# A change to a kernel

A Trainium2 kernel in raw Bass. Each change is traced through the code before it is run; then its result is given, and at the end why.

## The inputs

From the reference program:

~~~python
kernel_name = 'mk_metaformer_d1_conv_nchw512_r4_11ce72'
~~~

The reference program's inputs, by name, type and shape:

~~~text
x: float32 [4, 128, 16, 16]
L0_conv_gamma: float32 [128]
L0_conv_beta: float32 [128]
L0_conv_Wqkv: float32 [384, 128]
L0_conv_bqkv: float32 [384]
L0_conv_Wproj: float32 [128, 128]
L0_conv_bproj: float32 [128]
L0_ffn_qidx: int32 [128, 128]
L0_ffn_scales: float32 [1024]
L0_ffn_W: float32 [128, 128]
~~~

## The kernel

This version passes the check below.

~~~python
from contextlib import ExitStack
import concourse.bass as bass
from concourse import mybir
ALU = mybir.AluOpType
ACT = mybir.ActivationFunctionType
AX_X = mybir.AxisListType.X
F32 = mybir.dt.float32
I32 = mybir.dt.int32
NF4 = [-1.0, -0.6961928009986877, -0.5250730514526367, -0.39491748809814453, -0.28444138169288635,
       -0.18477343022823334, -0.09105003625154495, 0.0, 0.07958029955625534, 0.16093020141124725,
       0.24611230194568634, 0.33791524171829224, 0.44070982933044434, 0.5626170039176941,
       0.7229568362236023, 1.0]
NF4_BLOCK = 16
EPS_CHANNEL = 1e-6
EPS_ATTN = 1e-5
EPS_FFN = 1e-5
def metaformer_kernel(nc, x, gamma, beta, wqkv, bqkv, wproj, bproj, qidx, scales, wffn, out):
    B, C, HH, WW = x.shape
    T = HH * WW
    NH = 8
    D = C // NH
    P = 128
    NT = T // P
    GH = 4
    R = P // GH
    NG = NH // GH
    NGRP = B * NG
    NB = B * NH
    NJ = T // R
    NE = 12
    L = B - 1
    assert C == P and NT == 2 and D == 16 and T == 256 and R == 2 * D and B == 4
    MROW = (D, 0)
    x_v = x.rearrange("b c h w -> b c (h w)")
    out_v = out.rearrange("b c h w -> b c (h w)")
    col = lambda v: v.rearrange("(c a) -> c a", a=1)
    with ExitStack() as ctx:
        def sb(name, shape, dt=F32):
            return ctx.enter_context(nc.sbuf_tensor(name, shape, dt))
        def pb(name, shape):
            return ctx.enter_context(nc.psum_tensor(name, shape, F32))
        def sem(name):
            return ctx.enter_context(nc.semaphore(name))
        xs = sb("xs", [P, B, T])
        xb = sb("xb", [P, B, T])
        ident, cmat, avg = sb("ident", [P, P]), sb("cmat", [P, P]), sb("avg", [P, P])
        gcol, bcol, bpcol = sb("gcol", [P, 1]), sb("bcol", [P, 1]), sb("bpcol", [P, 1])
        braw, bsum = sb("braw", [P, 3]), sb("bsum", [P, 3])
        mask, ones = sb("mask", [P, NG]), sb("ones", [P, NG])
        bpv = sb("bpv", [P, 1])
        Q, K, V = range(3)
        bqk = sb("bqk", [P, 2, NG])
        wqkv_n = sb("wqkv_n", [P, 3, C])
        wproj_n, wffn_n = sb("wproj_n", [P, C]), sb("wffn_n", [P, C])
        wqk_t = sb("wqk_t", [P, 2, C])
        wv_t = sb("wv_t", [P, C])
        wx_t = sb("wx_t", [P, 2, C])
        wproj_t, wffn_t = wx_t[:, 0, :], wx_t[:, 1, :]
        qidx_i, qidx_f = sb("qidx_i", [P, C], I32), sb("qidx_f", [P, C])
        scale_s = sb("scale_s", [P, C // NF4_BLOCK])
        pick = sb("pick", [P, len(NF4), C])
        lora_s = sb("lora_s", [P, C // NF4_BLOCK, NF4_BLOCK])
        w2_t, w2c_t = sb("w2_t", [P, C]), sb("w2c_t", [P, C])
        wl_t = sb("wl_t", [P, 2, C])
        eps1, eps2 = sb("eps1", [P, 1]), sb("eps2", [P, 1])
        sq1, ln1v, rs1 = sb("sq1", [P, B, T]), sb("ln1v", [P, B, T]), sb("rs1", [P, B, T])
        tc = sb("tc", [P, B, T])
        qt = sb("qt", [P, B, NG, T])
        kt = sb("kt", [P, B, NG, T])
        vp = sb("vp", [P, B, NT, NH, R])
        mx = sb("mx", [P, NB, NT])
        ex = sb("ex", [P, NE, NT, T])
        ob = sb("ob", [P, B, NG, NJ, R])
        rden = sb("rden", [P, B, NJ, NG])
        on = sb("on", [P, B, NJ, NG, D])
        ot = sb("ot", [P, B, T])
        x1c = sb("x1c", [P, B, T])
        sq2, ln2v, rs2 = sb("sq2", [P, B, T]), sb("ln2v", [P, B, T]), sb("rs2", [P, B, T])
        cen = sb("cen", [P, T])
        fr = sb("fr", [P, B, T])
        res = sb("res", [P, B, T])
        S0, S1, S2, E0, E1, OB, MA, MB = (pb(n, [P, 2 * T]) for n in ("S0", "S1", "S2", "E0", "E1", "OB", "MA", "MB"))
        x_in = [sem(f"x_in{b}") for b in range(B)]
        wqkv_in, affine_in, braw_in = sem("wqkv_in"), sem("affine_in"), sem("braw_in")
        wproj_in, wffn_in, nf4_in, bproj_in = sem("wproj_in"), sem("wffn_in"), sem("nf4_in"), sem("bproj_in")
        fill_ok, ident_ok, cmat_ok, eps_ok = sem("fill_ok"), sem("ident_ok"), sem("cmat_ok"), sem("eps_ok")
        vones_ok, mask_ok, bsum_ok, bqk_ok = sem("vones_ok"), sem("mask_ok"), sem("bsum_ok"), sem("bqk_ok")
        pe_bb, pe_bpv, bpv_ok, xb_ok = sem("pe_bb"), sem("pe_bpv"), sem("bpv_ok"), sem("xb_ok")
        nf4_step, lora_ok = sem("nf4_step"), sem("lora_ok")
        pe_w, wqk_ok, wv_ok, pe_w2, w2_ok, pe_wx, wx_ok = (
            sem(n) for n in ("pe_w", "wqk_ok", "wv_ok", "pe_w2", "w2_ok", "pe_wx", "wx_ok"))
        pe_w2c, w2c_ok, pe_wl, wl_ok = (sem(n) for n in ("pe_w2c", "w2c_ok", "pe_wl", "wl_ok"))
        pe_c1, sq1_ok, pe_v1, ln1_ok, rs1_ok, tc_ok = (
            sem(n) for n in ("pe_c1", "sq1_ok", "pe_v1", "ln1_ok", "rs1_ok", "tc_ok"))
        pe_k, pe_q, k_ok, k1_ok, q_ok, pe_v, v_ok = (
            sem(n) for n in ("pe_k", "pe_q", "k_ok", "k1_ok", "q_ok", "pe_v", "v_ok"))
        pe_max, max_ok = sem("pe_max"), sem("max_ok")
        m_in = [sem(f"m_in{g}") for g in range(NGRP)]
        pe_s, ex_ok, pe_av, ob_ok = sem("pe_s"), sem("ex_ok"), sem("pe_av"), sem("ob_ok")
        rden_ok, on_ok, ot_ok = sem("rden_ok"), sem("on_ok"), sem("ot_ok")
        pe_x1, x1_ok, pe_c2, sq2_ok, pe_v2, ln2_ok, rs2_ok = (
            sem(n) for n in ("pe_x1", "x1_ok", "pe_c2", "sq2_ok", "pe_v2", "ln2_ok", "rs2_ok"))
        pe_f, fr_ok, res_ok, stored = (sem(n) for n in ("pe_f", "fr_ok", "res_ok", "stored"))
        cen_ok, late_sq = sem("cen_ok"), sem("late_sq")
        (last_ex, last_av, last_ob, last_rden, last_on, last_ot, last_c2, last_sq, last_v2, last_ln, last_rs,
         last_x1, last_x1c, last_f, last_fr, last_res) = (sem("last_" + n) for n in (
             "ex", "av", "ob", "rden", "on", "ot", "c2", "sq", "v2", "ln", "rs", "x1", "x1c", "f", "fr", "res"))
        UNITS = (NB - 2 * GH) // 2
        FIRST_LATE = NB - 2 * GH
        def max_heads(u):
            return (2 * GH + 2 * u, 2 * GH + 2 * u + 1)
        def exp_heads(u):
            g, r = divmod(u, 2)
            return (GH * g + 2, GH * g + 3) if r == 0 else (GH * g, GH * g + 1)
        EXP_ORDER = [v for u in range(UNITS) for v in exp_heads(u)] + list(range(FIRST_LATE, NB))
        EXP_AT = {v: n for n, v in enumerate(EXP_ORDER)}
        def max_bank(v):
            return (S0, S1, S2, OB)[v % GH] if v < 2 * GH else (S0, S1, S2)[(v - 2 * GH) % 3]
        def max_before(v):
            return v - GH if v < 2 * GH + 3 else v - 3
        def exp_bank(n):
            return (E0, E1)[n % 2] if n < FIRST_LATE else (S0, E0, E1, S1, S2, S0, E0, E1)[n - FIRST_LATE]
        CENTER1, VAR1 = (None, None, None, 0), (None, None, None, 1)
        KQ, VAL = (None, None, 1, 3), (None, 2, 4, 9)
        DIVIDE, PROJ = (5, 8), (6, 9)
        CENTER2, VAR2, GATE = (7, 10), (8, 11), (9,)
        W2, W2C, WL = 5, 7, 11
        LATE_G, LATE_B = NGRP - 3, L - 1
        def av_at(u):
            g, r = divmod(u - 2, 2)
            return g if r == 0 and 0 <= g < LATE_G else None
        def due(units, u):
            return units.index(u) if u in units else None
        def front(b):
            return (E0, E1, E0, OB)[b]
        LA, LX, LG = (OB, E0), (S1, S2), (S0, E1)
        def x1_bank(b):
            return S1 if b == LATE_B else MB
        block = ctx.enter_context(nc.Block())
        @block.sync
        def _(sp):
            sp.dma_start(xs[:, 0, :], x_v[0]).then_inc(x_in[0], 16)
            sp.dma_start(wqkv_n[:, :, :], wqkv.rearrange("(a p) c -> p a c", p=P)).then_inc(wqkv_in, 16)
            sp.dma_start(xs[:, 1, :], x_v[1]).then_inc(x_in[1], 16)
            with nc.allow_non_contiguous_dma(reason="small vectors, one element per partition"):
                for part in (Q, K, V):
                    sp.dma_start(braw[:, part:part + 1],
                                 bqkv.rearrange("(h p d a) -> p h d a", h=NH, p=3, a=1)[part]).then_inc(braw_in, 16)
            sp.dma_start(xs[:, 2, :], x_v[2]).then_inc(x_in[2], 16)
            sp.dma_start(wproj_n[:, :], wproj).then_inc(wproj_in, 16)
            sp.dma_start(wffn_n[:, :], wffn).then_inc(wffn_in, 16)
            sp.dma_start(qidx_i[:, :], qidx).then_inc(nf4_in, 16)
            sp.dma_start(scale_s[:, :], scales.rearrange("(o j) -> o j", o=P)).then_inc(nf4_in, 16)
            sp.dma_start(xs[:, 3, :], x_v[3]).then_inc(x_in[3], 16)
            with nc.allow_non_contiguous_dma(reason="the maxima, one element per partition, into rows"):
                for v in range(NB):
                    g, i = divmod(v, GH)
                    b, gi = divmod(g, NG)
                    row = R * i + MROW[gi]
                    sp.wait_ge(max_ok, v + 1)
                    sp.dma_start(qt[row:row + 1, b, gi, :], mx[:, v, :]).then_inc(m_in[g], 16)
            for b in range(L):
                sp.wait_ge(res_ok, b + 1)
                sp.dma_start(out_v[b], res[:, b, :]).then_inc(stored, 16)
            for t in range(NT):
                sp.wait_ge(last_res, t + 1)
                sp.dma_start(out_v[L][:, t * P:(t + 1) * P], res[:, L, t * P:(t + 1) * P]).then_inc(stored, 16)
            sp.wait_ge(stored, 16 * (L + NT))
        @block.gpsimd
        def _(pool):
            pool.wait_ge(fill_ok, 1)
            pool.affine_select(out=cmat[:, :], in_=cmat[:, :], compare_op=ALU.not_equal, fill=1.0 - 1.0 / C, base=0,
                               pattern=[[-1, P]], channel_multiplier=1).then_inc(cmat_ok, 1)
            pool.wait_ge(fill_ok, 2)
            pool.affine_select(out=ident[:, :], in_=ident[:, :], compare_op=ALU.not_equal, fill=1.0, base=0,
                               pattern=[[-1, P]], channel_multiplier=1).then_inc(ident_ok, 1)
            with nc.allow_non_contiguous_dma(reason="small vectors, one element per partition"):
                pool.dma_start(bpcol[:, :], col(bproj)).then_inc(bproj_in, 16)
            pool.memset(vp[:, :, :, :, D:R].rearrange("p b t h r -> p (b t h) r"), 1.0).then_inc(vones_ok, 1)
            pool.wait_ge(nf4_in, 32)
            pool.tensor_copy(qidx_f[:, :], qidx_i[:, :]).then_inc(nf4_step, 1)
            pool.wait_ge(nf4_step, 1)
            for k, value in enumerate(NF4):
                pool.tensor_scalar(pick[:, k, :], qidx_f[:, :], float(k), value, ALU.is_equal, ALU.mult).then_inc(nf4_step, 1)
            pool.wait_ge(bpv_ok, 1)
            for b in range(B):
                pool.wait_ge(x_in[b], 16)
                pool.tensor_scalar(xb[:, b, :], xs[:, b, :], bpv[:, 0:1], None, ALU.add).then_inc(xb_ok, 1)
            n, half = 1 + len(NF4), len(NF4) // 2
            while half:
                pool.wait_ge(nf4_step, n)
                pool.tensor_tensor(pick[:, 0:half, :], pick[:, 0:half, :], pick[:, half:2 * half, :], ALU.add).then_inc(nf4_step, 1)
                n, half = n + 1, half // 2
            pool.wait_ge(nf4_step, n)
            pool.tensor_tensor(lora_s[:, :, :], pick[:, 0, :].rearrange("o (j k) -> o j k", k=NF4_BLOCK),
                               scale_s[:, :].unsqueeze(2).to_broadcast([P, C // NF4_BLOCK, NF4_BLOCK]),
                               ALU.mult).then_inc(lora_ok, 1)
            for b in range(L):
                pool.wait_ge(fr_ok, b + 1)
                pool.tensor_tensor(res[:, b, :], fr[:, b, :], x1c[:, b, :], ALU.add).then_inc(res_ok, 1)
        @block.scalar
        def _(act):
            act.preload_act_table_set("natural_log_exp_and_others")
            with nc.allow_non_contiguous_dma(reason="small vectors, one element per partition"):
                act.dma_start(gcol[:, :], col(gamma)).then_inc(affine_in, 16)
                act.dma_start(bcol[:, :], col(beta)).then_inc(affine_in, 16)
            act.wait_ge(eps_ok, 2)
            def square1(b):
                act.wait_ge(pe_c1, b + 1)
                act.activation(sq1[:, b, :], front(b)[:, 0:T], ACT.Square).then_inc(sq1_ok, 1)
            def rstd1(b):
                act.wait_ge(pe_v1, b + 1)
                act.activation(ln1v[:, b, :], front(b)[:, T:2 * T], ACT.Ln, bias=eps1[:, 0:1], scale=1.0 + EPS_ATTN).then_inc(ln1_ok, 1)
                act.wait_ge(ln1_ok, b + 1)
                act.activation(rs1[:, b, :], ln1v[:, b, :], ACT.Exp, scale=-0.5).then_inc(rs1_ok, 1)
            def keep_q(b):
                act.wait_ge(pe_q, b + 1)
                for gi in range(NG):
                    act.activation(qt[:, b, gi, :], MA[:, T:2 * T], ACT.Identity, bias=bqk[:, Q, gi:gi + 1],
                                   scale=mask[:, gi:gi + 1]).then_inc(q_ok, 1)
            def keep_k1():
                act.wait_ge(pe_k, 2)
                for gi in range(NG):
                    act.activation(kt[:, 1, gi, :], MB[:, 0:T], ACT.Identity, bias=bqk[:, K, gi:gi + 1],
                                   scale=mask[:, gi:gi + 1]).then_inc(k1_ok, 1)
            def keep_v(b):
                act.wait_ge(pe_v, b + 1)
                if b == 0:
                    act.wait_ge(vones_ok, 1)
                act.activation(vp[:, b, :, :, 0:D].rearrange("p t h d -> p (t h) d"),
                               MA[:, 0:T].rearrange("p (x d) -> p x d", d=D), ACT.Copy).then_inc(v_ok, 1)
            def exponential(v):
                n = EXP_AT[v]
                act.wait_ge(pe_s, n + 1)
                if v >= NE:
                    act.wait_ge(pe_av, (v - NE) // GH + 1)
                act.activation(ex[:, v % NE, :, :].rearrange("p t q -> p (t q)"), exp_bank(n)[:, :], ACT.Exp,
                               scale=float(D) ** -0.5).then_inc(ex_ok, 1)
            def exponential_half(v, h):
                n = EXP_AT[v]
                act.wait_ge(pe_s, n + 1)
                act.wait_ge(pe_av, (v - NE) // GH + 1)
                act.activation(ex[:, v % NE, :, h * P:(h + 1) * P],
                               exp_bank(n)[:, :].rearrange("p (t q) -> p t q", t=NT)[:, :, h * P:(h + 1) * P], ACT.Exp,
                               scale=float(D) ** -0.5).then_inc(last_ex, 1)
            def square2(b):
                act.wait_ge(pe_c2, b + 1)
                act.activation(sq2[:, b, :], MA[:, 0:T], ACT.Square).then_inc(sq2_ok, 1)
            def rstd2(b):
                act.wait_ge(pe_v2, b + 1)
                act.activation(ln2v[:, b, :], MA[:, T:2 * T], ACT.Ln, bias=eps2[:, 0:1]).then_inc(ln2_ok, 1)
                act.wait_ge(ln2_ok, b + 1)
                act.activation(rs2[:, b, :], ln2v[:, b, :], ACT.Exp, scale=-0.5).then_inc(rs2_ok, 1)
            square1(0)
            rstd1(0)
            square1(1)
            rstd1(1)
            act.wait_ge(bqk_ok, 2)
            keep_q(0)
            square1(2)
            rstd1(2)
            keep_q(1)
            keep_k1()
            act.wait_ge(pe_wx, 1)
            act.activation(wx_t[:, :, :].rearrange("c a o -> c (a o)"), E1[:, 0:T], ACT.Copy).then_inc(wx_ok, 1)
            keep_v(0)
            act.wait_ge(pe_bpv, 1)
            act.wait_ge(bproj_in, 16)
            act.activation(bpv[:, :], MA[:, 0:1], ACT.Identity, bias=bpcol[:, 0:1]).then_inc(bpv_ok, 1)
            for u in range(UNITS):
                for v in exp_heads(u):
                    exponential(v)
                b = due(VAL, u)
                if b is not None:
                    keep_v(b)
                b = due(CENTER1, u)
                if b is not None:
                    square1(b)
                b = due(VAR1, u)
                if b is not None:
                    rstd1(b)
                b = due(KQ, u)
                if b is not None:
                    keep_q(b)
                b = due(CENTER2, u)
                if b is not None:
                    square2(b)
                b = due(VAR2, u)
                if b is not None:
                    rstd2(b)
            for v in range(FIRST_LATE, FIRST_LATE + GH):
                exponential(v)
            for h in range(NT):
                for v in range(FIRST_LATE + GH, NB):
                    exponential_half(v, h)
            rstd2(2)
            def last_square(t):
                act.wait_ge(last_c2, t + 1)
                act.activation(sq2[:, L, t * P:(t + 1) * P], LX[t][:, 0:P], ACT.Square).then_inc(last_sq, 1)
            def last_log(t):
                act.wait_ge(last_v2, t + 1)
                act.activation(ln2v[:, L, t * P:(t + 1) * P], LX[t][:, T:T + P], ACT.Ln, bias=eps2[:, 0:1]).then_inc(last_ln, 1)
            def last_rstd(t):
                act.wait_ge(last_ln, t + 1)
                act.activation(rs2[:, L, t * P:(t + 1) * P], ln2v[:, L, t * P:(t + 1) * P], ACT.Exp, scale=-0.5).then_inc(last_rs, 1)
            last_square(0)
            last_log(0)
            last_square(1)
            last_rstd(0)
            last_log(1)
            last_rstd(1)
        @block.vector
        def _(dve):
            dve.memset(cmat[:, :], -1.0 / C).then_inc(fill_ok, 1)
            dve.memset(ident[:, :], 0.0).then_inc(fill_ok, 1)
            dve.memset(avg[:, :], 1.0 / C).then_inc(fill_ok, 1)
            dve.memset(eps1[:, :], EPS_ATTN * EPS_CHANNEL).then_inc(eps_ok, 1)
            dve.memset(eps2[:, :], EPS_FFN).then_inc(eps_ok, 1)
            dve.wait_ge(ident_ok, 1)
            dve.tensor_reduce(mask[:, :], ident[:, :].rearrange("p (i g d) -> p g i d", i=GH, g=NG), mybir.AxisListType.XY,
                              ALU.add).then_inc(mask_ok, 1)
            for gi in range(NG):
                dve.tensor_reduce(ones[:, gi:gi + 1], ident[:, MROW[gi]:P:R], AX_X, ALU.add).then_inc(mask_ok, 1)
            wt = S2[:, 0:3 * C].rearrange("c (h p d) -> c p h d", h=NH, p=3)
            dve.wait_ge(pe_w, 1)
            for part in (K, Q):
                dve.tensor_copy(wqk_t[:, part, :].rearrange("c (h d) -> c h d", d=D), wt[:, part]).then_inc(wqk_ok, 1)
            dve.tensor_copy(wv_t[:, :].rearrange("c (h d) -> c h d", d=D), wt[:, V]).then_inc(wv_ok, 1)
            def scale1(b):
                dve.wait_ge(rs1_ok, b + 1)
                if b == 0:
                    dve.wait_ge(affine_in, 32)
                dve.scalar_tensor_tensor(tc[:, b, :], front(b)[:, 0:T], gcol[:, 0:1], rs1[:, b, :],
                                         ALU.mult, ALU.mult).then_inc(tc_ok, 1)
            def keep_k(b):
                dve.wait_ge(pe_k, b + 1)
                for gi in range(NG):
                    dve.tensor_scalar(kt[:, b, gi, :], MB[:, 0:T], mask[:, gi:gi + 1], bqk[:, K, gi:gi + 1],
                                      ALU.mult, ALU.add).then_inc(k_ok, 1)
            def maximum(v):
                dve.wait_ge(pe_max, v + 1)
                dve.tensor_reduce(mx[:, v, :], max_bank(v)[:, :].rearrange("p (t k) -> p t k", t=NT),
                                  AX_X, ALU.max, negate=True).then_inc(max_ok, 1)
            def turn_o(g):
                b, gi = divmod(g, NG)
                dve.wait_ge(pe_av, g + 1)
                dve.transpose(ob[:, b, gi, :, :].rearrange("p j e -> p (j e)"),
                              OB[:, gi * T:(gi + 1) * T]).then_inc(ob_ok, 1)
            def divide(b):
                dve.wait_ge(ob_ok, NG * (b + 1))
                dve.reciprocal(rden[:, b, :, :], ob[:, b, :, :, D].rearrange("p g j -> p j g")).then_inc(rden_ok, 1)
                dve.wait_ge(rden_ok, b + 1)
                dve.tensor_tensor(on[:, b, :, :, :], ob[:, b, :, :, 0:D].rearrange("p g j d -> p j g d"),
                                  rden[:, b, :, :].unsqueeze(3).to_broadcast([P, NJ, NG, D]), ALU.mult).then_inc(on_ok, 1)
                dve.wait_ge(on_ok, b + 1)
                dve.transpose(ot[:, b, :], on[:, b, :, :, :].rearrange("p j g d -> p (j g d)")).then_inc(ot_ok, 1)
            def keep_x1(b):
                dve.wait_ge(pe_x1, b + 1)
                dve.wait_ge(xb_ok, b + 1)
                dve.tensor_tensor(x1c[:, b, :], x1_bank(b)[:, 0:T], xb[:, b, :], ALU.add).then_inc(x1_ok, 1)
            def scale2(b):
                dve.wait_ge(pe_f, b + 1)
                dve.wait_ge(rs2_ok, b + 1)
                dve.tensor_tensor(fr[:, b, :], MB[:, T:2 * T], rs2[:, b, :], ALU.mult).then_inc(fr_ok, 1)
            scale1(0)
            dve.wait_ge(pe_bb, 1)
            dve.wait_ge(braw_in, 48)
            dve.tensor_tensor(bsum[:, :], MB[:, 0:3], braw[:, :], ALU.add).then_inc(bsum_ok, 1)
            dve.wait_ge(bsum_ok, 1)
            dve.wait_ge(mask_ok, 3)
            dve.tensor_scalar(bqk[:, Q, :], mask[:, :], bsum[:, Q:Q + 1], None, ALU.mult).then_inc(bqk_ok, 1)
            dve.scalar_tensor_tensor(bqk[:, K, :], mask[:, :], bsum[:, K:K + 1], ones[:, :], ALU.mult, ALU.add).then_inc(bqk_ok, 1)
            dve.wait_ge(bqk_ok, 2)
            keep_k(0)
            scale1(1)
            for v in range(GH):
                maximum(v)
            scale1(2)
            for v in range(GH, 2 * GH):
                maximum(v)
            for u in range(UNITS):
                for v in max_heads(u):
                    maximum(v)
                b = due(KQ, u)
                if b is not None:
                    keep_k(b)
                b = due(VAR1, u)
                if b is not None:
                    scale1(b)
                g = av_at(u)
                if g is not None:
                    turn_o(g)
                if u == W2:
                    dve.wait_ge(pe_w2, 1)
                    dve.tensor_copy(w2_t[:, :], OB[:, 0:C]).then_inc(w2_ok, 1)
                b = due(DIVIDE, u)
                if b is not None:
                    divide(b)
                b = due(GATE, u)
                if b is not None:
                    scale2(b)
                b = due(PROJ, u)
                if b is not None:
                    keep_x1(b)
                if u == W2C:
                    dve.wait_ge(pe_w2c, 1)
                    dve.tensor_copy(w2c_t[:, :], OB[:, 0:C]).then_inc(w2c_ok, 1)
            dve.wait_ge(pe_wl, 1)
            dve.tensor_copy(wl_t[:, :, :].rearrange("c a o -> c (a o)"), OB[:, 0:T]).then_inc(wl_ok, 1)
            turn_o(LATE_G)
            divide(LATE_B)
            scale2(1)
            keep_x1(LATE_B)
            turn_o(LATE_G + 1)
            dve.wait_ge(pe_c2, LATE_B + 1)
            dve.tensor_copy(cen[:, :], MA[:, 0:T]).then_inc(cen_ok, 1)
            dve.wait_ge(cen_ok, 1)
            dve.tensor_tensor(sq2[:, LATE_B, :], cen[:, :], cen[:, :], ALU.mult).then_inc(late_sq, 1)
            H = NJ // NT
            for t in range(NT):
                j = slice(t * H, (t + 1) * H)
                dve.wait_ge(last_av, t + 1)
                dve.transpose(ob[:, L, 1, j, :].rearrange("p j e -> p (j e)"),
                              LA[t][:, 0:P]).then_inc(last_ob, 1)
                dve.wait_ge(last_ob, t + 1)
                dve.wait_ge(ob_ok, NGRP - 1)
                dve.reciprocal(rden[:, L, j, :], ob[:, L, :, j, D].rearrange("p g j -> p j g")).then_inc(last_rden, 1)
                dve.wait_ge(last_rden, t + 1)
                dve.tensor_tensor(on[:, L, j, :, :], ob[:, L, :, j, 0:D].rearrange("p g j d -> p j g d"),
                                  rden[:, L, j, :].unsqueeze(3).to_broadcast([P, H, NG, D]), ALU.mult).then_inc(last_on, 1)
                dve.wait_ge(last_on, t + 1)
                dve.transpose(ot[:, L, t * P:(t + 1) * P], on[:, L, j, :, :].rearrange("p j g d -> p (j g d)")).then_inc(last_ot, 1)
            scale2(2)
            for t in range(NT):
                dve.wait_ge(last_x1, t + 1)
                dve.tensor_tensor(x1c[:, L, t * P:(t + 1) * P], LG[t][:, 0:P], xb[:, L, t * P:(t + 1) * P],
                                  ALU.add).then_inc(last_x1c, 1)
                dve.wait_ge(last_f, t + 1)
                dve.wait_ge(last_rs, t + 1)
                dve.tensor_tensor(fr[:, L, t * P:(t + 1) * P], LG[t][:, T:T + P], rs2[:, L, t * P:(t + 1) * P],
                                  ALU.mult).then_inc(last_fr, 1)
                dve.wait_ge(last_fr, t + 1)
                dve.wait_ge(last_x1c, t + 1)
                dve.tensor_tensor(res[:, L, t * P:(t + 1) * P], fr[:, L, t * P:(t + 1) * P], x1c[:, L, t * P:(t + 1) * P],
                                  ALU.add).then_inc(last_res, 1)
        @block.tensor
        def _(pe):
            free = {}
            def take(bank, sem_, value):
                if bank.name in free:
                    pe.wait_ge(*free[bank.name])
                free[bank.name] = (sem_, value)
            def turn(dst, src):
                return pe.transpose(dst, src, ident[:, :])
            def keep_warm(n, dst):
                for _ in range(n):
                    turn(dst, ident[:, :])
            def center1(b):
                pe.wait_ge(x_in[b], 16)
                if b == L:
                    pe.wait_ge(max_ok, 2 * GH)
                take(front(b), tc_ok, b + 1)
                pe.matmul(front(b)[:, 0:T], cmat[:, :], xs[:, b, :], start=True, stop=True).then_inc(pe_c1, 1)
            def var1(b):
                pe.wait_ge(sq1_ok, b + 1)
                pe.matmul(front(b)[:, T:2 * T], avg[:, :], sq1[:, b, :], start=True, stop=True).then_inc(pe_v1, 1)
            def project_k(b):
                pe.wait_ge(tc_ok, b + 1)
                if b == 1:
                    take(MB, k1_ok, NG)
                else:
                    take(MB, k_ok, NG * max(b, 1))
                pe.matmul(MB[:, 0:T], wqk_t[:, K, :], tc[:, b, :], start=True, stop=True).then_inc(pe_k, 1)
            def project_q(b):
                take(MA, q_ok, NG * (b + 1))
                pe.matmul(MA[:, T:2 * T], wqk_t[:, Q, :], tc[:, b, :], start=True, stop=True).then_inc(pe_q, 1)
            def values_of(b):
                take(MA, v_ok, b + 1)
                for t in range(NT):
                    last = pe.matmul(MA[:, t * C:(t + 1) * C], tc[:, b, t * P:(t + 1) * P],
                                     wv_t[:, :], start=True, stop=True)
                last.then_inc(pe_v, 1)
            def score_max(v, t):
                g, i = divmod(v, GH)
                b, gi = divmod(g, NG)
                r, n = R * i, (D, R)[gi]
                if t == 0:
                    if v >= GH:
                        pe.wait_ge(max_ok, max_before(v) + 1)
                    if i == 0:
                        if b == 1:
                            pe.wait_ge(k1_ok, gi + 1)
                        else:
                            pe.wait_ge(k_ok, NG * max(b - 1, 0) + gi + 1)
                        pe.wait_ge(q_ok, g + 1)
                last = pe.matmul(max_bank(v)[:, t * T:(t + 1) * T], qt[r:r + n, b, gi, t:T:NT], kt[r:r + n, b, gi, :],
                                 start=True, stop=True)
                if t == NT - 1:
                    last.then_inc(pe_max, 1)
            def score_exp(v, t):
                g, i = divmod(v, GH)
                b, gi = divmod(g, NG)
                r, n = R * i, (D + 1, R)[gi]
                at = EXP_AT[v]
                if t == 0:
                    if at % GH == 0:
                        pe.wait_ge(m_in[g], 16 * GH)
                    if at == 0:
                        pe.wait_ge(tc_ok, 3)
                    elif at == 1:
                        pe.wait_ge(wx_ok, 1)
                    elif at < FIRST_LATE:
                        pe.wait_ge(ex_ok, at - 1)
                    elif at == FIRST_LATE:
                        pe.wait_ge(max_ok, NB - 2)
                    elif at < FIRST_LATE + 3:
                        pe.wait_ge(ex_ok, at - 2)
                    elif at < FIRST_LATE + 5:
                        pe.wait_ge(max_ok, NB + at - FIRST_LATE - 4)
                    else:
                        pe.wait_ge(ex_ok, at - 4)
                last = pe.matmul(exp_bank(at)[:, t * T:(t + 1) * T], kt[r:r + n, b, gi, t * P:(t + 1) * P],
                                 qt[r:r + n, b, gi, :], start=True, stop=True)
                if t == NT - 1:
                    last.then_inc(pe_s, 1)
            def weigh(g):
                b, gi = divmod(g, NG)
                pe.wait_ge(ex_ok, GH * (g + 1))
                pe.wait_ge(v_ok, b + 1)
                take(OB, ob_ok, g + 1)
                for t in range(NT):
                    for i in range(GH):
                        last = pe.matmul(OB[R * i:R * i + R, gi * T:(gi + 1) * T], vp[:, b, t, NG * i + gi, :],
                                         ex[:, (GH * g + i) % NE, t, :], start=(t == 0), stop=(t == NT - 1))
                last.then_inc(pe_av, 1)
            def weigh_last(h):
                q = slice(h * P, (h + 1) * P)
                pe.wait_ge(last_ex, GH * (h + 1))
                for t in range(NT):
                    for i in range(GH):
                        last = pe.matmul(LA[h][R * i:R * i + R, 0:P], vp[:, L, t, NG * i + 1, :],
                                         ex[:, (NB - GH + i) % NE, t, q], start=(t == 0), stop=(t == NT - 1))
                last.then_inc(last_av, 1)
            def project_o(b):
                pe.wait_ge(ot_ok, b + 1)
                if b == LATE_B:
                    pe.wait_ge(ex_ok, FIRST_LATE + GH)
                take(x1_bank(b), x1_ok, b + 1)
                pe.matmul(x1_bank(b)[:, 0:T], wproj_t, ot[:, b, :], start=True, stop=True).then_inc(pe_x1, 1)
            def center2(b):
                pe.wait_ge(x1_ok, b + 1)
                take(MA, *((late_sq, 1) if b == LATE_B else (sq2_ok, b + 1)))
                pe.matmul(MA[:, 0:T], cmat[:, :], x1c[:, b, :], start=True, stop=True).then_inc(pe_c2, 1)
            def var2(b):
                if b == LATE_B:
                    pe.wait_ge(late_sq, 1)
                else:
                    pe.wait_ge(sq2_ok, b + 1)
                take(MA, rs2_ok, b + 1)
                pe.matmul(MA[:, T:2 * T], avg[:, :], sq2[:, b, :], start=True, stop=True).then_inc(pe_v2, 1)
            def feed(b):
                take(MB, fr_ok, b + 1)
                pe.matmul(MB[:, T:2 * T], w2c_t[:, :], x1c[:, b, :], start=True, stop=True).then_inc(pe_f, 1)
            pe.wait_ge(cmat_ok, 1)
            pe.wait_ge(fill_ok, 3)
            pe.wait_ge(ident_ok, 1)
            keep_warm(9, S0[:, 0:P])
            center1(0)
            pe.wait_ge(wqkv_in, 16)
            take(S2, wv_ok, 1)
            for a in range(3):
                last = turn(S2[:, a * C:(a + 1) * C], wqkv_n[:, a, :])
            last.then_inc(pe_w, 1)
            var1(0)
            center1(1)
            keep_warm(4, S0[:, 0:P])
            pe.wait_ge(affine_in, 32)
            pe.wait_ge(wqk_ok, 2)
            pe.wait_ge(wv_ok, 1)
            take(MB, bsum_ok, 1)
            pe.matmul(MB[:, 0:1], wqk_t[:, Q, :], bcol[:, :], start=True, stop=True)
            pe.matmul(MB[:, 1:2], wqk_t[:, K, :], bcol[:, :], start=True, stop=True)
            pe.matmul(MB[:, 2:3], wv_t[:, :], bcol[:, :],
                      start=True, stop=True).then_inc(pe_bb, 1)
            var1(1)
            keep_warm(4, S0[:, 0:P])
            project_k(0)
            project_q(0)
            center1(2)
            for t in range(NT):
                for v in range(GH):
                    score_max(v, t)
            var1(2)
            project_k(1)
            project_q(1)
            pe.wait_ge(wproj_in, 16)
            pe.wait_ge(wffn_in, 16)
            take(E1, wx_ok, 1)
            turn(E1[:, 0:C], wproj_n[:, :])
            turn(E1[:, C:2 * C], wffn_n[:, :]).then_inc(pe_wx, 1)
            for t in range(NT):
                for v in (4, 5):
                    score_max(v, t)
            values_of(0)
            for t in range(NT):
                for v in (6, 7):
                    score_max(v, t)
            pe.wait_ge(wx_ok, 1)
            take(MA, bpv_ok, 1)
            pe.matmul(MA[:, 0:1], wproj_t, bsum[:, V:V + 1], start=True, stop=True).then_inc(pe_bpv, 1)
            for u in range(UNITS):
                for t in range(NT):
                    for v in max_heads(u):
                        score_max(v, t)
                    for v in exp_heads(u):
                        score_exp(v, t)
                g = av_at(u)
                if g is not None:
                    weigh(g)
                b = due(VAL, u)
                if b is not None:
                    values_of(b)
                b = due(CENTER1, u)
                if b is not None:
                    center1(b)
                b = due(VAR1, u)
                if b is not None:
                    var1(b)
                b = due(KQ, u)
                if b is not None:
                    project_k(b)
                    project_q(b)
                b = due(GATE, u)
                if b is not None:
                    feed(b)
                b = due(PROJ, u)
                if b is not None:
                    project_o(b)
                b = due(CENTER2, u)
                if b is not None:
                    center2(b)
                b = due(VAR2, u)
                if b is not None:
                    var2(b)
                if u == W2:
                    pe.wait_ge(lora_ok, 1)
                    take(OB, w2_ok, 1)
                    pe.matmul(OB[:, 0:C], lora_s[:, :, :].rearrange("o j k -> o (j k)"), wffn_t,
                              start=True, stop=True).then_inc(pe_w2, 1)
                if u == W2C:
                    pe.wait_ge(w2_ok, 1)
                    take(OB, w2c_ok, 1)
                    pe.matmul(OB[:, 0:C], cmat[:, :], w2_t[:, :], start=True, stop=True).then_inc(pe_w2c, 1)
                if u == WL:
                    pe.wait_ge(w2c_ok, 1)
                    take(OB, wl_ok, 1)
                    pe.matmul(OB[:, 0:C], wproj_n[:, :], cmat[:, :], start=True, stop=True)
                    pe.matmul(OB[:, C:2 * C], wproj_n[:, :], w2c_t[:, :], start=True, stop=True).then_inc(pe_wl, 1)
            for t in range(NT):
                for v in range(FIRST_LATE, FIRST_LATE + GH):
                    score_exp(v, t)
            weigh(LATE_G)
            feed(1)
            for t in range(NT):
                for v in range(FIRST_LATE + GH, NB):
                    score_exp(v, t)
            project_o(LATE_B)
            weigh(LATE_G + 1)
            center2(LATE_B)
            pe.wait_ge(xb_ok, B)
            take(OB, last_res, NT)
            feed(LATE_B)
            pe.wait_ge(ob_ok, NGRP - 1)
            weigh_last(0)
            var2(LATE_B)
            weigh_last(1)
            for t in range(NT):
                pe.matmul(LX[t][:, 0:P], cmat[:, :], xb[:, L, t * P:(t + 1) * P], start=True, stop=False)
            def last_center(t):
                pe.wait_ge(last_ot, t + 1)
                pe.matmul(LX[t][:, 0:P], wl_t[:, 0, :], ot[:, L, t * P:(t + 1) * P], start=False, stop=True).then_inc(last_c2, 1)
            def last_var(t):
                pe.wait_ge(last_sq, t + 1)
                pe.matmul(LX[t][:, T:T + P], avg[:, :], sq2[:, L, t * P:(t + 1) * P], start=True, stop=True).then_inc(last_v2, 1)
            def last_feed(t):
                pe.matmul(LG[t][:, T:T + P], wl_t[:, 1, :], ot[:, L, t * P:(t + 1) * P], start=False, stop=True).then_inc(last_f, 1)
            def last_project(t):
                pe.matmul(LG[t][:, 0:P], wproj_t, ot[:, L, t * P:(t + 1) * P], start=True, stop=True).then_inc(last_x1, 1)
            pe.wait_ge(wl_ok, 1)
            last_center(0)
            for t in range(NT):
                pe.matmul(LG[t][:, T:T + P], w2c_t[:, :], xb[:, L, t * P:(t + 1) * P], start=True, stop=False)
            last_var(0)
            last_center(1)
            last_feed(0)
            last_project(0)
            last_var(1)
            last_feed(1)
            last_project(1)
_INS = ['x', 'L0_conv_gamma', 'L0_conv_beta', 'L0_conv_Wqkv', 'L0_conv_bqkv', 'L0_conv_Wproj', 'L0_conv_bproj',
        'L0_ffn_qidx', 'L0_ffn_scales', 'L0_ffn_W']
def kernel(**inputs):
    import numpy as _np
    import concourse.bacc as _bacc
    from concourse import mybir as _mybir
    from concourse.bass_utils import run_bass_kernel_spmd as _run
    nc = _bacc.Bacc("TRN2", target_bir_lowering=False, num_devices=1)
    arrays, args = {}, []
    for name in _INS:
        a = _np.ascontiguousarray(inputs[name])
        arrays[f"in_{name}_dram"] = a
        args.append(nc.dram_tensor(f"in_{name}_dram", a.shape, _mybir.dt.from_np(a.dtype), kind="ExternalInput").ap())
    shape = inputs['x'].shape
    out = nc.dram_tensor("out_0_dram", shape, _mybir.dt.float32, kind="ExternalOutput").ap()
    metaformer_kernel(nc, *args, out)
    r = _run(nc, [arrays], core_ids=[0])
    return r.results[0]["out_0_dram"]
~~~

## The check

Each version is built for the chip and then run in the instruction-level simulator with its race detector on. The run must end, and the outputs must be finite and agree with the reference within bounds. A version can fail by a data race, a semaphore race, a deadlock, NaN or inf, wrong values, a read of memory that it has not written, or a refusal by the build. The simulator fills memory that was never written with NaN and refuses most reads of bytes that still belong to an earlier tile.

## Change 1, to the kernel above

~~~diff
--- before.py
+++ after.py
@@ -76,7 +76,6 @@
         ot = sb("ot", [P, B, T])
         x1c = sb("x1c", [P, B, T])
         sq2, ln2v, rs2 = sb("sq2", [P, B, T]), sb("ln2v", [P, B, T]), sb("rs2", [P, B, T])
-        cen = sb("cen", [P, T])
         fr = sb("fr", [P, B, T])
         res = sb("res", [P, B, T])
         S0, S1, S2, E0, E1, OB, MA, MB = (pb(n, [P, 2 * T]) for n in ("S0", "S1", "S2", "E0", "E1", "OB", "MA", "MB"))
@@ -101,7 +100,6 @@
         pe_x1, x1_ok, pe_c2, sq2_ok, pe_v2, ln2_ok, rs2_ok = (
             sem(n) for n in ("pe_x1", "x1_ok", "pe_c2", "sq2_ok", "pe_v2", "ln2_ok", "rs2_ok"))
         pe_f, fr_ok, res_ok, stored = (sem(n) for n in ("pe_f", "fr_ok", "res_ok", "stored"))
-        cen_ok, late_sq = sem("cen_ok"), sem("late_sq")
         (last_ex, last_av, last_ob, last_rden, last_on, last_ot, last_c2, last_sq, last_v2, last_ln, last_rs,
          last_x1, last_x1c, last_f, last_fr, last_res) = (sem("last_" + n) for n in (
              "ex", "av", "ob", "rden", "on", "ot", "c2", "sq", "v2", "ln", "rs", "x1", "x1c", "f", "fr", "res"))
@@ -133,7 +131,7 @@
             return units.index(u) if u in units else None
         def front(b):
             return (E0, E1, E0, OB)[b]
-        LA, LX, LG = (OB, E0), (S1, S2), (S0, E1)
+        LA, LX, LG = (S1, E0), (OB, S2), (S0, E1)
         def x1_bank(b):
             return S1 if b == LATE_B else MB
         block = ctx.enter_context(nc.Block())
@@ -293,7 +291,7 @@
             for h in range(NT):
                 for v in range(FIRST_LATE + GH, NB):
                     exponential_half(v, h)
-            rstd2(2)
+            square2(2)
             def last_square(t):
                 act.wait_ge(last_c2, t + 1)
                 act.activation(sq2[:, L, t * P:(t + 1) * P], LX[t][:, 0:P], ACT.Square).then_inc(last_sq, 1)
@@ -304,6 +302,7 @@
                 act.wait_ge(last_ln, t + 1)
                 act.activation(rs2[:, L, t * P:(t + 1) * P], ln2v[:, L, t * P:(t + 1) * P], ACT.Exp, scale=-0.5).then_inc(last_rs, 1)
             last_square(0)
+            rstd2(2)
             last_log(0)
             last_square(1)
             last_rstd(0)
@@ -412,10 +411,6 @@
             scale2(1)
             keep_x1(LATE_B)
             turn_o(LATE_G + 1)
-            dve.wait_ge(pe_c2, LATE_B + 1)
-            dve.tensor_copy(cen[:, :], MA[:, 0:T]).then_inc(cen_ok, 1)
-            dve.wait_ge(cen_ok, 1)
-            dve.tensor_tensor(sq2[:, LATE_B, :], cen[:, :], cen[:, :], ALU.mult).then_inc(late_sq, 1)
             H = NJ // NT
             for t in range(NT):
                 j = slice(t * H, (t + 1) * H)
@@ -430,7 +425,6 @@
                                   rden[:, L, j, :].unsqueeze(3).to_broadcast([P, H, NG, D]), ALU.mult).then_inc(last_on, 1)
                 dve.wait_ge(last_on, t + 1)
                 dve.transpose(ot[:, L, t * P:(t + 1) * P], on[:, L, j, :, :].rearrange("p j g d -> p (j g d)")).then_inc(last_ot, 1)
-            scale2(2)
             for t in range(NT):
                 dve.wait_ge(last_x1, t + 1)
                 dve.tensor_tensor(x1c[:, L, t * P:(t + 1) * P], LG[t][:, 0:P], xb[:, L, t * P:(t + 1) * P],
@@ -443,6 +437,8 @@
                 dve.wait_ge(last_x1c, t + 1)
                 dve.tensor_tensor(res[:, L, t * P:(t + 1) * P], fr[:, L, t * P:(t + 1) * P], x1c[:, L, t * P:(t + 1) * P],
                                   ALU.add).then_inc(last_res, 1)
+                if t == 0:
+                    scale2(2)
         @block.tensor
         def _(pe):
             free = {}
@@ -549,13 +545,10 @@
                 pe.matmul(x1_bank(b)[:, 0:T], wproj_t, ot[:, b, :], start=True, stop=True).then_inc(pe_x1, 1)
             def center2(b):
                 pe.wait_ge(x1_ok, b + 1)
-                take(MA, *((late_sq, 1) if b == LATE_B else (sq2_ok, b + 1)))
+                take(MA, sq2_ok, b + 1)
                 pe.matmul(MA[:, 0:T], cmat[:, :], x1c[:, b, :], start=True, stop=True).then_inc(pe_c2, 1)
             def var2(b):
-                if b == LATE_B:
-                    pe.wait_ge(late_sq, 1)
-                else:
-                    pe.wait_ge(sq2_ok, b + 1)
+                pe.wait_ge(sq2_ok, b + 1)
                 take(MA, rs2_ok, b + 1)
                 pe.matmul(MA[:, T:2 * T], avg[:, :], sq2[:, b, :], start=True, stop=True).then_inc(pe_v2, 1)
             def feed(b):
@@ -666,16 +659,15 @@
                     score_exp(v, t)
             project_o(LATE_B)
             weigh(LATE_G + 1)
+            pe.wait_ge(x1_ok, LATE_B + 1)
+            weigh_last(0)
             center2(LATE_B)
             pe.wait_ge(xb_ok, B)
             take(OB, last_res, NT)
-            feed(LATE_B)
-            pe.wait_ge(ob_ok, NGRP - 1)
-            weigh_last(0)
+            for t in range(NT):
+                pe.matmul(LX[t][:, 0:P], cmat[:, :], xb[:, L, t * P:(t + 1) * P], start=True, stop=False)
+            weigh_last(1)
             var2(LATE_B)
-            weigh_last(1)
-            for t in range(NT):
-                pe.matmul(LX[t][:, 0:P], cmat[:, :], xb[:, L, t * P:(t + 1) * P], start=True, stop=False)
             def last_center(t):
                 pe.wait_ge(last_ot, t + 1)
                 pe.matmul(LX[t][:, 0:P], wl_t[:, 0, :], ot[:, L, t * P:(t + 1) * P], start=False, stop=True).then_inc(last_c2, 1)
@@ -697,6 +689,7 @@
             last_var(1)
             last_feed(1)
             last_project(1)
+            feed(LATE_B)
 _INS = ['x', 'L0_conv_gamma', 'L0_conv_beta', 'L0_conv_Wqkv', 'L0_conv_bqkv', 'L0_conv_Wproj', 'L0_conv_bproj',
         'L0_ffn_qidx', 'L0_ffn_scales', 'L0_ffn_W']
 def kernel(**inputs):
~~~

### Trace

1. The hunks in order.
 - `cen`, `cen_ok` and `late_sq` are removed.
 - `LA` goes from (OB, E0) to (S1, E0), and `LX` from (S1, S2) to (OB, S2). `LG` stays (S0, E1).
 - Scalar: `square2(2)` replaces `rstd2(2)` after the half exponentials, and `rstd2(2)` moves behind `last_square(0)`.
 - Vector: the `cen` copy and multiply go, and `scale2(2)` moves into the last loop after t == 0.
 - Tensor: `center2` and `var2` use `sq2_ok` for every b. The tail is now `wait x1_ok 3`, `weigh_last(0)`, `center2(2)`, `wait xb_ok`, `take(OB, last_res, NT)`, the two `LX` openers, `weigh_last(1)`, `var2(2)`. `feed(2)` comes last, and `pe.wait_ge(ob_ok, NGRP - 1)` is gone.

2. Constants: B=4, NG=2, NGRP=8, NB=32, UNITS=12, FIRST_LATE=24, LATE_G=5, LATE_B=2, L=3. `turn_o(5)` reads OB[:, T:2T], `turn_o(6)` reads OB[:, 0:T], and `ob_ok` reaches 7 after `turn_o(6)`. Remaining names: no line still uses `cen`, `cen_ok` or `late_sq`.

3. Does `weigh_last(0)` in S1 meet earlier users? S1 held late exp n=27 (`exp_bank` index 3), head 27, read by `exponential(27)`, `ex_ok` 28. `project_o(2)` waits `ex_ok, FIRST_LATE + GH` = 28, then writes S1[:, 0:T]. `keep_x1(2)` reads it and raises `x1_ok` to 3. The new `pe.wait_ge(x1_ok, LATE_B + 1)` precedes `weigh_last(0)`. S1[:, 0:P] is then free. The seam closes here.

4. `weigh_last(0)` waits `last_ex` 4. Scalar order is four exponentials for 24..27, h=0 for 28..31 (`last_ex` 1..4), then h=1 (5..8). `last_ex` counts only these. Its inputs are ex slots (28+i)%12 = 4..7; the half writes wait `pe_av` (28-12)//4+1 = 5, as before. Heads 16..19 used those slots and group 4 is `pe_av` 5. Closed.

5. `weigh_last(1)` writes E0[:, 0:P]. E0's users among the late indices are n=25 and n=30 (list S0,E0,E1,S1,S2,S0,E0,E1). Head 30's halves are both read before `last_ex` reaches 8, and `weigh_last(1)` waits for 8. Vector's `LA[1]` read waits `last_av` 2. This bank is as it was.

6. Now OB as `LX[0]`. Opener t=0 writes OB[:, 0:P] with start=True, and `last_var(0)` writes OB[:, T:T+P]. Earlier OB users are `weigh(5)` in columns T:2T and `weigh(6)` in columns 0:T, read by `turn_o(5)` and `turn_o(6)`. What orders the opener after `turn_o(6)`? The `ob_ok` 7 wait was removed, so `take` must supply it. `weigh(6)` called `take(OB, ob_ok, 7)`, leaving free[OB] = (ob_ok, 7). `take(OB, last_res, NT)` then emits `pe.wait_ge(ob_ok, 7)` before registering, and it stands ahead of the openers. That line closes it. Nobody calls `take(OB)` later, so `last_res` is never waited on by the tensor queue.

7. Opener t=1 writes S2[:, 0:P]. S2's last reader is exp n=28, head 28, both halves. In Scalar order the h=1 half of head 28 is `last_ex` 5. Before the change `weigh_last(1)`, with its wait of 8, came ahead of the openers. Now the openers come before `weigh_last(1)`, after only `weigh_last(0)`, which waits `last_ex` 4. Do other waits in between cover `last_ex` 5? `center2(2)` does `wait x1_ok 3` and `take(MA, ...)`, emitting free[MA]. Predecessors on MA: CENTER2 holds b=0 at u=7 and b=1 at u=10, VAR2 b=0 at 8 and b=1 at 11, VAL b=3 at 9, so the last take is `var2(1)`, (rs2_ok, 2). Scalar produced that inside unit 11, before the late exponentials. `xb_ok` 4 comes from GpSimd, and `ob_ok` 7 from Vector.

8. Does `ob_ok` 7 imply `last_ex` 5? `turn_o(6)` waits `pe_av` 7, i.e. `weigh(6)`, which waits `ex_ok` 28. That stops at heads 24..27, before any half exponential. Vector ahead of it: `scale2(1)` needs `rs2_ok` 2, `keep_x1(2)` needs `pe_x1` 3. None depends on `last_ex`. The tensor queue itself waited on nothing that carries `last_ex` 5: `score_exp(31)` at=31 waits `ex_ok` 27. So no edge covers the h=1 read of head 28.

9. Test the overlap of bytes. `exponential_half(28, 1)` reads S2 viewed as (t q), columns t*256 + 128..255, that is 128:256 and 384:512. The opener for t=1 writes `LX[1][:, 0:P]`, columns 0:128 of S2. Byte ranges are disjoint; the h=0 read (columns 0:128 and 256:384) is covered by `last_ex` 4. But both are the same bank and quadrants. The Trainium skill's PSUM page states that two engines on the same bank × quadrant at once raise `PSUM_COLLISION`, disjoint columns included. The form counted here is a bank conflict within a data race.

10. Is the pair close in time? After `last_ex` 4 the Scalar queue goes straight to `exponential_half(28, 1)`, a read of 256 elements per partition. Tensor must first run 8 matmuls of 128 columns, then `center2(2)` with 256 fp32 columns, then opener 0, before opener 1. By the ScalarE page the half activation costs about 186 ns + 213 ns or a little more. Eight fp32 matmuls plus `center2` plus opener 0 probably take longer in time, so a physical collision is doubtful, yet nothing orders them. Whether the detector reports an unordered bank pair or only a simultaneous one decides the matter.

11. Compare orders in the passing code. `feed` there writes MB[:, T:2T] for b=1 while `keep_k` reads are long past; `var2` writes MA's upper half after `sq2_ok`. `weigh(6)` in OB[:, 0:T] waits through `take` for `ob_ok` 6, `turn_o(5)` of the other half. Passing code thus puts a wait between engines sharing a bank even for disjoint columns.

12. Other tail places. `square2(2)` waits `pe_c2` 3; `sq2_ok` goes 3; `var2(2)` waits it. `rstd2(2)` needs `pe_v2` 3. `last_square(0)` sits before it and needs `last_center(0)`, whose `last_ot` 1 needs `last_av` 1 and Vector only, and `wl_ok`. `var2(2)` precedes `last_center(0)` and needs only `square2(2)`. No cycle.

13. Vector: after t=0's `last_res`, `scale2(2)` waits `pe_f` 3 from the final `feed(2)`. `last_project(1)`, `last_feed(1)` and `last_var(1)` need `last_sq` 2 and `last_ot` 2, done before the loop. `feed(2)` calls `take(MB, fr_ok, 3)`, emitting (fr_ok, 2), met by `scale2(1)`. LG E1: head 31 h=1 is covered by `last_ex` 8. Accumulation in OB: `last_center(0)` continues columns 0:P before `last_var(0)` starts T:T+P, so bits hold; S2 likewise. Vector's LA[0] read of S1 meets no later write.

14. The fault met first would be opener 1 on S2 against `exponential_half(28, 1)`, unordered in one bank with disjoint bytes. Every other move closes, OB through the emitted `ob_ok` 7. The forecast leans to a race report over a pass, with doubt because the bytes differ and the tensor work ahead likely delays the write.

Verdict before the run: it fails with a data race (chance of passing: 42 in 100).

### Result

The version failed with a data race.

~~~text
PsumBankConflict: PSUM bank conflict (core 0): PE WRITE(S2) and the earlier Activation READ(S2) both use PSUM bank 2, partitions 0-31, and nothing orders them: the earlier instruction is Activation instruction #69 and engine PE is only synchronized with Activation instructions through #68.
Prior Instruction I-353 : ACT Activation wait:S[pe_av]>=5 out=[dt.float32@ex_set+2176:[[6144, 128], [256, 2], [1, 128]]] in=[dt.float32@S2_set+128:[[512, 128], [256, 2], [1, 128]], 0, 0.25, 0] func=ActivationFunctionType.Exp  update:S[last_ex]++1
Current Instruction I-1005 :  PE Matmult out=[dt.float32@S2_set:[[512, 128], [1, 128]]] in=[dt.float32@xb_set+896:[[1024, 128], [1, 128]], dt.float32@cmat_set:[[128, 128], [1, 128]]] start_tensor_calc=True stop_tensor_calc=False tile_size=(128, 128) tile_position=(0, 0) 
~~~

## Trying a fix

Steps 7 to 10 found this. I-353 reads `S2_set+128`: it is `exponential_half(28, 1)`, Activation #69. I-1005 is the t == 1 opener, writing S2[:, 0:P]. `last_ex` 4 covers only #68; the opener needs `last_ex` 5, waited for there to keep the new order.

~~~diff
--- before.py
+++ after.py
@@ -666,4 +666,5 @@
             take(OB, last_res, NT)
             for t in range(NT):
+                pe.wait_ge(last_ex, GH + t)
                 pe.matmul(LX[t][:, 0:P], cmat[:, :], xb[:, L, t * P:(t + 1) * P], start=True, stop=False)
             weigh_last(1)
~~~

At t == 1 the wait is for `last_ex` 5, raised by the very read named, so S2 is free of Scalar before the opener. At t == 0 the wait for 4 is already met. Scalar reaches 5 without anything later from Tensor, so no cycle arises, and later increments follow the counted ones on one engine. S0, E0 and E1 remain behind `last_ex` 8. A hidden fault in the moved tail is the remaining risk; none shows in OB, MA or MB. Chance of passing: 93 in 100.

The patched version passed the check.

The run confirms the forecast: the patched version passed the check; it was not run on a chip. The patch cures the fault. Its wait at t == 0 is already met by `weigh_last(0)`, and the one at t == 1 asks for exactly `last_ex` 5. It gives up only the overlap of the second opener with `exponential_half(28, 1)`, and both openers stay ahead of `weigh_last(1)`. No other printed place needs the same mend.

## Why change 1 failed

The deciding rule, from the PSUM page of the Trainium skill, is that two engines on one bank and quadrant need an order even at disjoint columns. Before the change `weigh_last(1)` stood ahead of both openers, and its `pe.wait_ge(last_ex, GH * (h + 1))` is a wait for 8. On a chip an overlap would raise `PSUM_COLLISION` and can give the read wrong data. Whether these two instructions overlap in time is not run.

The trace in hindsight. The forecast was right. Steps 7 to 9 decided it.

Step 13 is false where it says `last_sq` 2 and `last_ot` 2 are "done before the loop". Only `last_ot` 2 comes from Vector's earlier loop; `last_sq` 2 comes from `last_square(1)` on Scalar, which nothing places before Vector's last loop. No cycle follows, because `last_square(1)` does not depend on `scale2(2)`.

Step 11's "after `sq2_ok`" holds in the passing code for b = 0 and 1 only; for b == LATE_B that `var2` waits for `late_sq`. The ordering that the step draws from it is unaffected.

Step 10's "a physical collision is doubtful" rested on guessed matmul times. Its open doubt is settled for the checker: the message objects because "nothing orders them". The patched version passed, so no second fault lay behind this one.

To carry over. When a PSUM bank gets a new role or its first write moves ahead of a wait, find the last access to the bank by each other engine, read or write, including the second half of a split read, and count whether a wait before the write covers it. Disjoint columns in the same bank and quadrant do not excuse a missing wait.
